# A change to a kernel

A Trainium2 kernel in raw Bass. Each change is traced through the code before it is run; then its result is given, and at the end why.

## The inputs

From the reference program:

~~~python
kernel_name = 'mk_gps_d1_gnn_r32_6e814c'
~~~

The reference program's inputs, by name, type and shape:

~~~text
x: float32 [3125, 256]
src: int32 [50000]
dst: int32 [50000]
L0_gnn_W: float32 [8, 256, 256]
L0_gnn_att_src: float32 [8, 256]
L0_gnn_att_dst: float32 [8, 256]
L0_gnn_bias_gat: float32 [8, 256]
L0_gnn_gate_weights: float32 [8]
L0_gnn_ln_gamma: float32 [256]
L0_gnn_ln_beta: float32 [256]
L0_gnn_Wo: float32 [256, 256]
L0_gnn_bo: float32 [256]
L0_mix_w_norm1: float32 [256]
L0_mix_w_qkv: float32 [256, 768]
L0_mix_w_out: float32 [256, 256]
L0_mix_b_out: float32 [256]
L0_mix_w_norm2: float32 [256]
L0_ffn_gate_w: float32 [256, 16]
L0_ffn_gate_b: float32 [16]
L0_ffn_w1: float32 [16, 256, 512]
L0_ffn_b1: float32 [16, 512]
L0_ffn_w2: float32 [16, 512, 256]
L0_ffn_b2: float32 [16, 256]
L0_ffn_gamma: float32 [256]
L0_ffn_beta: float32 [256]
~~~

## The kernel

This version passes the check below. Parts that the changes do not touch are left out, as marked.

~~~python
from contextlib import ExitStack
import concourse.bass as bass
from concourse import mybir
P = 128
N, D, H = 3125, 256, 8
KD = D // P
NT = -(-N // P)
NP = NT * P
LAST = N - (NT - 1) * P
NE = 50000
CHUNKS = -(-NE // P)
DW = P // H
WINDOWS = -(-N // DW)
STEPS = CHUNKS + WINDOWS - 1
G, HG = 16, 8
GROUPS = -(-STEPS // G)
SJ = -(-(GROUPS * G) // P)
SP_ = SJ * P
ONE, AS = D, D + 1
# ... lines 20 to 27 left out
HD = D // QH
E, F, FK = 16, 512, 512 // P
# ... lines 30 to 38 left out
AX = mybir.AxisListType
ds = bass.ds
class Count:
    def __init__(self, sem, n=1, base=0):
        self.sem, self.n, self.base = sem, n, base
# ... lines 44 to 49 left out
def wait(eng, count, t, k=None):
    v = count.at(t, k)
    if not isinstance(v, int) or v > 0:
        eng.wait_ge(count.sem, v)
# ... lines 54 to 74 left out
def tile(T, t, lo, hi):
    return T[:, t, lo:hi] if isinstance(t, int) else T[:, ds(t, 1), lo:hi].rearrange("p t f -> p (t f)")
# ... lines 77 to 82 left out
class Line:
    def __init__(self, sem):
        self.sem, self.n = sem, 0
# ... lines 86 to 88 left out
    def do(self, ins):
        ins.then_inc(self.sem, 1)
        self.n += 1
        self.eng.wait_ge(self.sem, self.n)
class Loads:
    def __init__(self, sem):
        self.sem, self.n = sem, 0
    def expect(self, n):
        self.n += n
    def wait(self, eng, but=0):
        eng.wait_ge(self.sem, 16 * (self.n - but))
def build(nc, a, out):
    with ExitStack() as top:
        def dram(name, shape, dt=F32):
            return nc.dram_tensor(name, shape, dt, kind="Internal").ap()
        def sb(name, shape, dt=F32, ctx=top):
            return ctx.enter_context(nc.sbuf_tensor(name, shape, dt))
        def ps(ctx, name, shape=(P, 512)):
            return ctx.enter_context(nc.psum_tensor(name, list(shape), F32))
        def sem(name):
            return top.enter_context(nc.semaphore(name))
# ... lines 110 to 114 left out
        cst = sb("cst", [P, 4 * P + 16 + SJ + 2 * NT + 1 + HG * H + 2 * E + 2 * P + G + 1])
        ident, tri, ones, same_win = (cst[:, i * P:(i + 1) * P] for i in range(4))
        o = 4 * P
        iota16, step_no = cst[:, o:o + 16], cst[:, o + 16:o + 16 + SJ]
        o += 16 + SJ
# ... lines 120 to 140 left out
        gw = sb("gw", [P, H], ctx=node_ctx)
        WoT = sb("WoT", [P, KD, D], ctx=node_ctx)
        gwb = sb("gwb", [P, D], ctx=node_ctx)
        bob = sb("bob", [P, D], ctx=node_ctx)
        ms = sb("ms", [P, NT], ctx=node_ctx)
        v_chain = Line(sem("v_chain"))
        consts = Loads(sem("consts_loaded"))
        moves = Loads(sem("sp_moved"))
        s_gate = sem("s_gate")
        edge_ctx = ExitStack()
        srcT = sb("srcT", [P, CHUNKS], U32, edge_ctx)
        step_tab = sb("step_tab", [1, SP_ // G, TAB], I32, edge_ctx)
        free_at = sb("free_at", [1, CHUNKS], I32, edge_ctx)
        step_chunk = dram("step_chunk", (2, SP_), I32)
        stepT = sb("stepT", [P, 4, SP_], ctx=edge_ctx)
        dlocT, lastT, keepT, joinT = (stepT[:, i, :] for i in range(4))
# ... lines 157 to 162 stand in the diff
            ends = sb("ends", [1, 3, C1], ctx=ctx)
            junk = sb("junk", [P, C1], ctx=ctx)
            may_go = sb("may_go", [1, CHUNKS], ctx=ctx)
            cs = sb("cs", [P, 6, SJ], ctx=ctx)
            cnt = sb("cnt", [P, 2], ctx=ctx)
            place_of = sb("place_of", [P, 2], ctx=ctx)
            by_tile = sb("by_tile", [P, 2, NT], ctx=ctx)
            gsd = sb("gsd", [P, SJ, P + 2], I32, ctx)
            turns = sb("turns", [P, SJ, P + 1], ctx=ctx)
            flags = sb("flags", [P, SJ, P + 1], ctx=ctx)
            sc = sb("sc", [P, 4, SJ], ctx=ctx)
            flagged = sem("flagged")
            tab = sb("tab", [P, SJ, 3, P], ctx=ctx)
# ... lines 176 to 185 left out
            gmx = sb("gmx", [P, 2], ctx=ctx)
# ... lines 187 to 192 left out
            xT = sb("xT", [P, 2, KD, P], ctx=ctx)
            ez = sb("ez", [P, 2, 2 * D], ctx=ctx)
            mz = sb("mz", [P, 2, 2 * D], ctx=ctx)
            qk = sb("qk", [P, 2, 2 * D], ctx=ctx)
            vv = sb("vv", [P, 2, KD, P + 1], ctx=ctx)
            pT = [ps(ctx, f"pT{c}") for c in range(2)]
            pQ = [ps(ctx, f"pQ{c}") for c in range(2)]
# ... lines 200 to 207 stand in the diff
            pj = [pT[0], pT[1], pQ[0], pQ[1], pV[0]]
            pw4 = [pQ[0], pQ[1], pV[0], pV[1]]
            ones_in, v_W, v_gw, v_stat = sem("ones_in"), sem("v_W"), sem("v_gw"), sem("v_stat")
            a_gw, a_rs = sem("a_gw"), sem("a_rs")
            normed, copied, xT_ps, xT_sb = (Count(sem(n)) for n in ("normed", "copied", "xT_ps", "xT_sb"))
            qkv_ps, elu_e, v_sb = Count(sem("qkv_ps")), Count(sem("elu_e")), Count(sem("v_sb"), 2)
            qk_sb, a_sb, kv_done = Count(sem("qk_sb"), 2), Count(sem("a_sb"), 2), Count(sem("kv_done"))
            qT_ps, qT_sb = Count(sem("qT_ps")), Count(sem("qT_sb"))
            with nc.Block() as block:
                @block.sync
                def _(sp):
                    sp.dma_start(cst[:, :], a["cst"][:, :]).then_inc(consts.sem, 16)
                    sp.dma_start(end_i[:, :], a["chunk_end"][:, :]).then_inc(consts.sem, 16)
                    sp.dma_start(ends[:, 2, :], a["chunk_no"][:, :]).then_inc(consts.sem, 16)
                    sp.dma_start(srcT[:, :], a["src_T"][:, :]).then_inc(consts.sem, 16)
                    consts.wait(sp)
                    for k in range(KD):
                        sp.dma_start(W[:, k, :, :], a["W"][:, k * P:(k + 1) * P, :].rearrange("h p d -> p h d")).then_inc(s_W, 16)
# ... lines 226 to 231 stand in the diff
                        sp.sem_inc(s_gate, 1)
                        wait(sp, copied, t)
                        sp.sem_inc(s_gate, 1)
                        sp.dma_start(row(node_rows, t), tile(xna, t, 0, RW)).then_inc(moves.sem, 16)
                    def store_flags(t, c, r):
                        if isinstance(t, int) and 7 <= t < 7 + SJ:
                            j = t - 7
# ... lines 239 to 243 left out
                    moves.expect(NT + 1 + SJ)
                    moves.wait(sp)
                @block.gpsimd
                def _(pool):
# ... lines 248 to 250 left out
                    for j in range(SJ):
                        pool.indirect_dma_start(gsd[:, j, :], None, a["dst_chunk"][:, :], at_row(rowc[:, 0, j:j + 1])).then_inc(s_gsd, 16)
                    pool.wait_ge(s_gsd, 16 * SJ)
                    with nc.allow_non_contiguous_dma(reason="a word of each step"):
                        pool.dma_start(step_chunk[0, :].rearrange("(p j) -> p j", j=SJ), rowc[:, 0, :].bitcast(I32)).then_inc(s_chunk_row, 16)
                        pool.dma_start(step_chunk[1, :].rearrange("(p j) -> p j", j=SJ), gsd[:, :, P + 1]).then_inc(s_chunk_row, 16)
# ... lines 257 to 259 left out
                def _(act):
                    consts.wait(act)
# ... lines 262 to 264 left out
                    act.dma_start(gw[:, :], a["gate_weights"].partition_broadcast(P)).then_inc(s_wq, 16)
# ... lines 266 to 289 left out
                    def vs(t, c, r):
                        wait(act, kv_done, t - 2)
                        act.sem_inc(s_gate, 1)
                        for g in range(KD):
                            act.activation(vv[:, c, g, 0:P], pV[c][:, g * P:(g + 1) * P], ACT.Copy, scale=col(rr, t)).then_inc(v_sb.sem, 1)
                    act.wait_ge(v_gw, 1)
                    act.activation(gw[:, :], gw[:, :], ACT.Exp, bias=gmx[:, 0:1], accum_out=gmx[:, 1:2]).then_inc(a_gw, 1)
                    act.wait_ge(v_stat, NT + 3)
                    def qTs(t, c, r):
                        wait(act, qT_ps, t)
                        act.activation(qT[:, :, t * P:(t + 1) * P] if isinstance(t, int) else qT[:, :, ds(t * P, P)],
                                       pq[:, 0:D].rearrange("p (k f) -> p k f", k=KD), ACT.Copy).then_inc(qT_sb.sem, 1)
                    pipeline(act, NT, [(3, qTs), (0, copies), (1, exps), (1, vs)])
                @block.tensor
                def _(pe):
                    consts.wait(pe)
                    pe.wait_ge(end_ready, 1)
                    pe.matmul(pE[:, 0:C1], ones[0:1, :], ends[:, 1, :], start=True, stop=True).then_inc(ends_ps, 1)
                    pe.matmul(pW[:, 0:C1], ones[0:1, :], ends[:, 0, :], start=True, stop=True).then_inc(ends_ps, 1)
# ... lines 309 to 322 left out
                    for j in range(2 * H):
                        k, h = j // H, j % H
                        pe.wait_ge(a_wq, j // 2 + 1)
                        for d in range(KD):
                            mm = pe.matmul(pq[:, 2 * j:2 * j + 2], WT[:, k, h, d, :], attT[:, d, h, :], start=(d == 0), stop=(d == KD - 1))
# ... lines 328 to 336 left out
                    def qkv(t, c, r):
# ... lines 338 to 344 left out
                        for k in range(KD):
                            pe.matmul(pV[c][:, 0:D], xT[:, c, k, :], wq[:, k, 2 * D:3 * D], start=(k == 0), stop=(k == KD - 1))
                        for k in range(KD):
                            mm = pe.matmul(pV[c][:, D:D + 2 * H], xT[:, c, k, :], V[:, k, :], start=(k == 0), stop=(k == KD - 1))
                        mm.then_inc(qkv_ps.sem, 1)
                    def kv(t, c, r):
# ... lines 351 to 353 left out
                        m = LAST if last else P
                        for g in range(KD):
                            mm = pe.matmul(pK[:, g, :], qk[0:m, c, D + g * P:D + (g + 1) * P], vv[0:m, c, g, :],
                                           start=first and g == 0, stop=last, skip_group_check=True)
                        mm.then_inc(kv_done.sem, 1)
                        wait(pe, qT_sb, t - 1)
                        for k in range(KD):
                            mm = pe.transpose(pq[:, k * P:(k + 1) * P], qk[:, c, k * P:(k + 1) * P], ident)
                        mm.then_inc(qT_ps.sem, 1)
                    pipeline(pe, NT, [(3, kv), (0, xTs), (1, qkv)])
                    wait(pe, a_sb, NT - 1)
                    for j in range(SJ):
                        pe.wait_ge(tabs, j + 1)
# ... lines 367 to 372 stand in the diff
                    dve.memset(eps[:, 0:1], LN_EPS)
                    dve.memset(eps[:, 1:2], RMS_EPS)
                    dve.memset(eps[:, 2:3], 0.0)
                    line.do(dve.memset(vv[:, :, :, P:P + 1], 1.0))
                    consts.wait(dve)
                    line.do(dve.tensor_scalar(end_i[:, :], end_i[:, :], 4, None, ALU.arith_shift_right))
                    line.do(dve.tensor_scalar(ends[:, 0, :], end_i[:, :], -1.0, float(WINDOWS - 1), ALU.mult, ALU.add))
# ... lines 380 to 382 left out
                    for j in range(SJ):
# ... lines 384 to 405 left out
                    for j in range(5):
                        dve.wait_ge(s_x[j], 16)
# ... lines 408 to 419 left out
                    line.do(dve.reciprocal(rs[:, :], rs[:, :]))
# ... lines 421 to 423 left out
                    dve.reciprocal(rr[:, :], rr[:, :]).then_inc(v_stat, 1)
                    dve.wait_ge(v_stat, NT + 3)
                    dve.wait_ge(s_wq, 48)
                    line.do(dve.tensor_reduce(gmx[:, 0:1], gw[:, :], AX.X, ALU.max))
                    dve.tensor_scalar(gmx[:, 0:1], gmx[:, 0:1], -1.0, None, ALU.mult).then_inc(v_gw, 1)
                    dve.wait_ge(steps_ps, 2)
                    dve.tensor_copy(V[:, :, :].rearrange("p k (i h) -> p k h i", i=2), pq[:, 0:4 * H].rearrange("p (k h i) -> p k h i", h=H, i=2)).then_inc(v_W, 1)
# ... lines 431 to 434 left out
                    def elu(t, c, r):
# ... lines 436 to 442 left out
                        dve.tensor_scalar(tile(xna, t, AS, AS + H), pV[c][:, D:D + H], 0.0, None, ALU.add).then_inc(a_sb.sem, 1)
                        dve.tensor_scalar(tile(ad, t, 0, H), pV[c][:, D + H:D + 2 * H], 0.0, None, ALU.add).then_inc(a_sb.sem, 1)
                    def flag_turns():
                        dve.wait_ge(s_gsd, 16 * SJ)
                        dve.memset(turns[:, :, P:P + 1], 1.0)
                        line.do(dve.tensor_tensor(turns[:, :, 0:P], gsd[:, :, 1:P + 1], gsd[:, :, 0:P], ALU.not_equal))
                    def flag_values():
                        dve.tensor_scalar(flags[:, :, :], turns[:, :, :], -BIG, None, ALU.mult).then_inc(flagged, 1)
                        line.do(dve.tensor_tensor(sc[:, 0, :], gsd[:, :, 1], cs[:, 3, :], ALU.subtract))
                    def step_codes():
# ... lines 453 to 455 left out
                    def step_joins():
# ... lines 457 to 459 left out
                    def step_planes(j):
                        def part():
                            dve.tensor_scalar(tab[:, j, 0, :], gsd[:, j, 1:P + 1], cs[:, 3, j:j + 1], None, ALU.subtract)
                            dve.tensor_scalar(tab[:, j, 1, :], ones, sc[:, 2, j:j + 1], None, ALU.mult)
                            dve.tensor_scalar(tab[:, j, 2, :], ones, sc[:, 3, j:j + 1], None, ALU.mult).then_inc(tabs, 1)
                        return part
                    def chunk_part(i, lo, hi):
                        def part():
                            dve.wait_ge(s_chunk_row, 48)
                            by_step = chunk_row[:, i, :].rearrange("o (q s j) -> o j q s", s=G, j=SJ)
                            for j in range(lo, hi):
                                g = slice(j * P // G, (j + 1) * P // G)
                                if i == 0:
                                    line.do(dve.tensor_scalar(step_tab[:, g, G], by_step[:, j, :, G - 1], 1.0, None, ALU.add))
# ... lines 474 to 488 stand in the diff
                        for b in range(P // HD):
                            s = slice(b * HD, (b + 1) * HD)
                            dve.tensor_copy(kvd[s, g, b * HD:(b + 1) * HD], pK[s, g, b * HD:(b + 1) * HD])
                            dve.tensor_copy(kvd[s, g, P + b:P + b + 1], pK[s, g, P:P + 1])
                    for j in range(SJ):
# ... lines 494 to 499 stand in the diff
        ad_step = dram("ad_step", (SP_, P))
        MW = HG * (H + 1)
        top_rows = dram("top_rows", (GROUPS * G, DW * MW + H + 1))
        with ExitStack() as ctx:
            gad = sb("gad", [P, SJ, P], ctx=ctx)
            adsd = sb("adsd", [P, SP_ // HG, H], ctx=ctx)
            s_gad = sem("s_gad")
            moves.expect(2)
# ... lines 508 to 517 left out
            after = sb("after", [P, P], ctx=ctx)
# ... lines 519 to 521 left out
            pick1 = sb("pick1", [P, G], ctx=ctx)
            car = sb("car", [P, V2, 1], ctx=ctx)
            shr = sb("shr", [P, V2, 2], ctx=ctx)
            shm = sb("shm", [P, V2, G], ctx=ctx)
            rsc = sb("rsc", [P, V2, G], ctx=ctx)
            pexp = sb("pexp", [P, V2, G, H], ctx=ctx)
            topl = sb("topl", [P, V2, G, H + 1], ctx=ctx)
            topd = sb("topd", [P, V2, 2, MW], ctx=ctx)
# ... lines 530 to 536 stand in the diff
            mm_ = sb("mm", [P, SJ, P], ctx=ctx)
            resetT = sb("resetT", [P, SP_], ctx=ctx)
            mall = flat[:, 0:SP_]
            mdT = flat[:, SP_:3 * SP_].rearrange("p (j d i h) -> p j d i h", d=DW, i=2, h=H)
            pM, pS, pC = ps(ctx, "pM"), ps(ctx, "pS"), ps(ctx, "pC")
            pO = [ps(ctx, f"pO{i}") for i in range(PB)]
            eq_ps, z_ps_ = pM[:, 0:2 * P], pM[:, 2 * P:3 * P]
            ex_ps, tl_ps, td_ps = pS[:, 0:P], pS[:, P:2 * P], pS[:, 2 * P:2 * P + 2 * MW]
# ... lines 545 to 551 stand in the diff
            sq = sb("sq", [P, D], ctx=ctx)
            hx = sb("hx", [P, 2, D], ctx=ctx)
# ... lines 554 to 563 stand in the diff
            fetched, as_in = sem("fetched"), Count(sem("as_in"))
            masks, eqT_ps, eqT_sb = qkv_ps.then(NT, 2), normed.then(NT), copied.then(NT)
            z_ps, z_low, z_sb, stat = elu_e.then(NT), Count(sem("z_low")), v_sb.then(NT), Count(sem("stat"), 9)
            lm_in, chain_ps, share, rs_ps = qk_sb.then(NT), a_sb.then(NT, 2), Count(sem("share"), 2), kv_done.then(NT)
            turned, p_in, tl_in = Count(sem("turned"), 2), Count(sem("p_in")), qT_ps.then(NT)
            td_in_ps, td_in = Count(sem("td_in_ps")), qT_sb.then(NT)
            pw_in, prod, acced, den_in = Count(sem("pw_in"), 2), Count(sem("prod"), G, 1 + AHEAD * G), Count(sem("acced"), G), Count(sem("den_in"))
            md_ps, md_sb = Count(sem("md_ps")), Count(sem("md_sb"))
            UPTO, CHAIN, AFTER, CARRY, TOP, LESS, SCALE, KEEP, LASTS = range(1, 10)
            def groups(stages):
                for tau in range(GROUPS + max(lag for lag, _ in stages)):
# ... lines 575 to 580 stand in the diff
                return T[:, g * G:(g + n) * G]
            def turns_of(k):
                return PARTS * 16 * (k // V3)
            adsd_moves = moves.n
            with nc.Block() as block:
                @block.gpsimd
                def _(pool):
                    for j in range(SJ):
# ... lines 589 to 603 left out
                def _(dve):
# ... lines 605 to 607 left out
                    dve.memset(ml[:, SJ - 1, :, :], 0.0)
                    line.do(dve.memset(co[:, 0:1], -BIG))
                    line.do(dve.memset(acc[:, V3 - 1, HG - 1, :], 0.0))
                    def mask_eq(g):
# ... lines 612 to 614 left out
                    def mask_ad(g):
# ... lines 616 to 637 left out
                    def max_carry(g):
# ... lines 639 to 642 left out
                    def max_top(g):
# ... lines 644 to 646 left out
                    def max_less(g):
                        wait(dve, stat, g, TOP)
                        dve.tensor_scalar(shr[:, g % V2, 0:1], car[:, g % V2, :], top_[:, g % V2, 0:1], 0.0, ALU.subtract, ALU.min).then_inc(stat.sem, 1)
                    def old_scale(g):
# ... lines 651 to 668 left out
                    def accumulate(s):
                        def stage(g):
                            k, n = 2 * g + s // HG, g * G + s
                            if s % HG == 0 and k >= V3:
                                dve.wait_ge(s_agg[k % V3], turns_of(k))
                                wait(dve, den_in, k - V3)
                            wait(dve, prod, g, s + 1)
                            if n:
                                dve.wait_ge(acced.sem, n)
                            if s == 0:
                                wait(dve, stat, g, KEEP)
                            before = acc[:, k % V3, s % HG - 1, 0:D + 1] if s % HG else acc[:, (k - 1) % V3, HG - 1, 0:D + 1]
# ... lines 681 to 700 stand in the diff
                            line.do(dve.tensor_scalar(resetT[:, :], resetT[:, :], -1.0, BIG, ALU.add, ALU.mult))
                    def heads(g):
                        if g == GROUPS - 1:
                            dve.wait_ge(s_top, 16 * (GROUPS + SJ))
                            line.do(dve.tensor_scalar(has[:, :, :], ml[:, :, :, H], -1.0, BIG, ALU.add, ALU.mult))
                            dve.tensor_tensor(mm_[:, :, :].rearrange("p j (d h) -> p j d h", h=H), ml[:, :, :, 0:H], has[:, :, :].unsqueeze(3).to_broadcast([P, SJ, DW, H]),
                                              ALU.add).then_inc(md_sb.sem, 1)
# ... lines 708 to 710 left out
                    def z_sum(t):
# ... lines 712 to 714 left out
                    def z_inverse(t):
                        wait(dve, on_sb, t, 1)
                        dve.reciprocal(rz[:, QH:2 * QH], rz[:, 0:QH]).then_inc(on_sb.sem, 1)
                    @node_tile
                    def divide(t):
                        wait(dve, on_sb, t, 2)
                        for g in range(KD):
                            ins = dve.tensor_tensor(on[:, g * P:(g + 1) * P].rearrange("p (b m) -> p b m", m=HD), z_of[:, g, 0:P].rearrange("p (b m) -> p b m", m=HD),
# ... lines 723 to 729 stand in the diff
                        s = slice(j * 4 * P, min((j + 1) * 4 * P, SP_))
                        before = mall[:, 4 * P - 1:4 * P] if j else -BIG
                        ins = dve.tensor_tensor_scan(mall[:, s], resetT[:, s], (pM, pX)[j][:, 0:s.stop - s.start], before, ALU.add, ALU.max)
                        if j:
                            ins.then_inc(md_sb.sem, 1)
                        else:
                            line.do(ins)
                    for i in (1, 0):
                        wait(dve, md_ps, 2 - i)
                        for j in range(2):
                            n = slice(j * 4, min((j + 1) * 4, SJ))
                            ins = dve.tensor_copy(mdT[:, n, :, i, :], pO[2 - 2 * i + j][:, 0:(n.stop - n.start) * P].rearrange("p (j d h) -> p j d h", d=DW, h=H))
                        ins.then_inc(md_sb.sem, 1)
                @block.scalar
                def _(act):
                    def copy_as(g):
# ... lines 746 to 751 left out
                        for s in range(G):
                            ins = act.activation(asb[:, g % V2, s, :], rows[:, ds(at[s], 1), AS:AS + H].rearrange("p c h -> p (c h)"), ACT.Copy)
                        ins.then_inc(as_in.sem, 1)
# ... lines 755 to 784 left out
                    def keep_den(i):
                        def stage(g):
                            k = 2 * g + i
                            wait(act, acced, g, (i + 1) * HG)
                            act.activation(dall[:, k * HG:(k + 1) * HG], acc[:, k % V3, :, D], ACT.Copy).then_inc(den_in.sem, 1)
# ... lines 790 to 804 left out
                    groups([(1, mean_square), (1, copy_h), (1, fifth), (1, last_flags), (1, last_max), (3, keep_den(0)), (3, keep_den(1)), (1, shrink), (1, exps), (0, copy_eq),
                            (1, copy_top), (0, copy_on), (0, copy_as)])
                @block.tensor
                def _(pe):
                    pe.sem_inc(prod.sem, 1)
                    def eq_turn(g):
# ... lines 811 to 815 left out
                    def scores(g):
# ... lines 817 to 823 left out
                    def last_heads(g):
# ... lines 825 to 827 left out
                    def carries(g):
                        wait(pe, stat, g, CHAIN)
                        pe.matmul(car_ps, same_head[0:H, :], co[:, g * G:g * G + G], start=True, stop=True).then_inc(chain_ps.sem, 1)
                    def turn_back(g):
# ... lines 832 to 847 left out
                    def product(lo, hi):
                        def stage(g):
                            for s in range(lo, hi):
                                n = g * G + s
                                if s % 4 == 0:
                                    at[:] = nc.values_load_multi_w_load_instructions(step_tab[0:1, g, s:s + 4], engines=(mybir.EngineType.PE,), min_val=0, max_val=RING - 1,
                                                                                  skip_runtime_bounds_check_because="a chunk's slot")[1]
                                    if s % HG == 0:
                                        wait(pe, pw_in, g, s // HG + 1)
                                        pe.sem_inc(s_gate, 1)
                                if n >= PB:
                                    pe.wait_ge(acced.sem, n - PB + 1)
                                    pe.sem_inc(s_gate, 1)
                                pe.matmul(pO[n % PB][:, 0:D + 1], pw[:, s // HG, s % HG, :], rows[:, ds(at[s % 4], 1), 0:D + 1].rearrange("p c f -> p (c f)"),
                                          start=True, stop=True).then_inc(prod.sem, 1)
                        return 2, stage
                    consts.wait(pe)
                    @node_tile
                    def num(t):
# ... lines 867 to 875 left out
                        mm.then_inc(onT_ps.sem, 1)
                    @node_tile
                    def out_proj(t):
                        wait(pe, onT_sb, t)
                        for k in range(KD):
                            pe.matmul(pX[:, 0:D], onT[:, k, :], wo[:, k, :], start=(k == 0), stop=False)
                        pe.matmul(pX[:, 0:D], ones[0:1, :], mbo[0:1, :], start=False, stop=False)
# ... lines 883 to 896 stand in the diff
                    wait(pe, eqT_sb, GROUPS - 1)
                    wait(pe, md_sb, 0)
                    for j in range(SJ):
                        mm = pe.transpose((pM, pX)[j // 4][:, j % 4 * P:(j % 4 + 1) * P], mm_[:, j, :], ident)
                    mm.then_inc(md_ps.sem, 1)
                    wait(pe, acced, GROUPS - 1)
                    for i in (1, 0):
                        wait(pe, md_sb, 1 - i) if i == 0 else wait(pe, den_in, 2 * GROUPS - 1)
                        for j in range(SJ):
                            mm = pe.transpose(pO[2 - 2 * i + j // 4][:, j % 4 * P:(j % 4 + 1) * P], (mall, dall)[i][:, j * P:(j + 1) * P], ident)
# ... lines 907 to 919 stand in the diff
                        sp.dma_start(row(mix_rows, t), hx[:, t % 2, :]).then_inc(s_x2[t % 2], 16)
                    sp.wait_ge(s_gad, 16 * SJ)
                    sp.dma_start(ad_step.rearrange("(j p) n -> p j n", p=P), gad[:, :, :]).then_inc(moves.sem, 16)
                    moves.wait(sp, 1)
                    sp.dma_start(adsd[:, :, :], ad_step.rearrange("(g s) (d h) -> (s d) g h", s=HG, h=H)).then_inc(moves.sem, 16)
                    def load_flags(g):
                        wait(sp, stat, g - V2, TOP)
                        sp.dma_start(flg[:, g % V2, :], flag_rows[g * G * H:(g + 1) * G * H, :]).then_inc(s_flg[g % V2], 16)
                    def store(i):
                        def stage(g):
                            k = 2 * g + i
                            for q in range(PARTS):
                                wait(sp, acced, g, i * HG + (q + 1) * HP)
                                sp.dma_start(agg_rows[k * HG + q * HP:k * HG + (q + 1) * HP, :, :].rearrange("s p f -> p s f"),
                                             acc[:, k % V3, q * HP:(q + 1) * HP, 0:D]).then_inc(s_agg[k % V3], 16)
# ... lines 935 to 940 left out
                    def load_tops(g):
                        if g == GROUPS - 1:
                            sp.wait_ge(s_top, 16 * GROUPS)
                            for j in range(SJ):
                                n = min(P, GROUPS * G - j * P)
                                sp.dma_start(ml[0:n, j, :, :], tops[j * P:j * P + n, :, :]).then_inc(s_top, 16)
                    groups([(0, load_flags), (2, load_tops), (1, store_x2), (2, store(0)), (1, store_top), (2, store(1))])
# ... lines 948 to 950 left out
                    moves.expect(1)
# ... lines 952 to 955 left out
        edge_ctx.close()
# ... lines 957 to 959 left out
        with ExitStack() as ctx:
# ... lines 961 to 964 left out
            consts.expect(1)
# ... lines 966 to 970 left out
            AG = sb("AG", [P, 2, H, D], ctx=ctx)
# ... lines 972 to 981 left out
            both = sb("both", [P, 2, E], ctx=ctx)
# ... lines 983 to 993 left out
            consts.expect(3 + KD)
# ... lines 995 to 1008 left out
            with nc.Block() as block:
                @block.sync
                def _(sp):
                    sp.dma_start(wn2[:, :], a["mix_w_norm2"].partition_broadcast(P)).then_inc(consts.sem, 16)
                    sp.wait_ge(s_mdw, 32)
                    sp.dma_start(md_win.rearrange("(j p d) m -> p j (d m)", p=P, d=DW), mdw[:, :, :]).then_inc(moves.sem, 16)
                    moves.expect(1)
                    moves.wait(sp)
                    sp.dma_start(mdg[:, :, :, :], md_win[0:NP, :].rearrange("(t p) (i h) -> p t i h", p=P, h=H)).then_inc(moves.sem, 16)
                    moves.expect(1)
                    for k in range(KD):
                        sp.dma_start(W[:, k, :, :], a["W"][:, k * P:(k + 1) * P, :].rearrange("h p d -> p h d")).then_inc(consts.sem, 16)
                    sp.dma_start(betb[:, :], a["ffn_beta"].partition_broadcast(P)).then_inc(consts.sem, 16)
                    sp.dma_start(gtw[:, :, :], a["ffn_gate_w"].rearrange("(k p) n -> p k n", p=P)).then_inc(consts.sem, 16)
                    sp.dma_start(gtb[:, :], a["ffn_gate_b"].partition_broadcast(P)).then_inc(consts.sem, 16)
# ... lines 1024 to 1035 left out
                def _(pool):
# ... lines 1037 to 1046 left out
                    def with_bias(t, c, r):
                        wait(pool, r_sum, t - 2)
                        pool.sem_inc(s_gate, 1)
                        pool.tensor_tensor(xg[:, c, :], tile(xna, t, 0, D), gwb[:, :], ALU.add).then_inc(xg_in.sem, 1)
                    def with_x(t, c, r):
                        if isinstance(t, int) and t == 0:
                            consts.wait(pool)
# ... lines 1054 to 1056 left out
                        pool.tensor_tensor(xt[:, c, :], xt[:, c, :], bob[:, :], ALU.add).then_inc(x_sum.sem, 1)
# ... lines 1058 to 1078 left out
                def _(act):
# ... lines 1080 to 1091 left out
                    def own_rows(t, c, r):
# ... lines 1093 to 1095 left out
                        for h in range(H):
                            ins = act.activation(own[:, c, h, :], tile(xna, t, 0, D), ACT.Copy, scale=al[:, 1, t, h:h + 1] if isinstance(t, int) else al[:, 1, ds(t, 1), h:h + 1].rearrange("p t h -> p (t h)"))
                        ins.then_inc(own_in.sem, 1)
# ... lines 1099 to 1132 left out
                def _(pe):
                    consts.wait(pe)
# ... lines 1135 to 1142 left out
                    def weigh(lo, hi):
                        def stage(t, c, r):
                            if lo == 0:
                                wait(pe, r_sum, t - 1)
                            for i in range(lo, hi):
# ... lines 1148 to 1151 left out
                            if hi == 4:
# ... lines 1153 to 1160 left out
                    def project(t, c, r):
                        wait(pe, nT_sb, t)
                        wait(pe, y_sum, t - 1)
                        for k in range(KD):
                            mm = pe.matmul(pG[:, 0:D], nT[:, c, k, :], WoT[:, k, :], start=(k == 0), stop=(k == KD - 1))
# ... lines 1166 to 1173 left out
                    def rank(t, c, r):
# ... lines 1175 to 1178 left out
                        pe.matmul(pY[:, D + 2 * E:D + 3 * E], ones, both[:, c, :], start=True, stop=True).then_inc(rank_ps.sem, 1)
# ... lines 1180 to 1186 left out
                def _(dve):
                    def neighbours(lo, hi):
                        def stage(t, c, r):
                            if lo == 0:
                                dve.wait_ge(s_AG[c], (r + 1) * 16)
                                wait(dve, own_in, t)
                            for h in range(lo, hi):
                                ins = dve.scalar_tensor_tensor(out=own[:, c, h, :], in0=AG[:, c, h, :], scalar=al[:, 0, t, h:h + 1] if isinstance(t, int) else al[:, 0, ds(t, 1), h:h + 1].rearrange("p t h -> p (t h)"),
                                                               in1=own[:, c, h, :], op0=ALU.mult, op1=ALU.add)
                            if hi == H:
                                ins.then_inc(agg_in.sem, 1)
# ... lines 1198 to 1225 left out
                    def inverse(i, counts):
                        def stage(t, c, r):
                            wait(dve, counts[2], t)
                            dve.reciprocal(st[:, c, i, 7:8], st[:, c, i, 7:8]).then_inc(counts[3].sem, 1)
# ... lines 1230 to 1243 left out
                    def top(i):
                        def stage(t, c, r):
# ... lines 1246 to 1252 left out
                            if step == 0:
                                ins = dve.tensor_reduce(value(k), lgt[:, c, k, :], AX.X, ALU.max)
                            elif step == 1:
                                ins = dve.scalar_tensor_tensor(out=tk[:, c, 0, :], in0=lgt[:, c, k, :], scalar=value(k), in1=from_end, op0=ALU.is_equal, op1=ALU.mult)
                            elif step == 2:
                                ins = dve.tensor_reduce(last[:, c, k:k + 1], tk[:, c, 0, :], AX.X, ALU.max)
                            elif step == 3:
                                ins = dve.tensor_scalar(one_hot(k), from_end, last[:, c, k:k + 1], None, ALU.is_equal)
                            elif k == 0:
                                ins = dve.scalar_tensor_tensor(out=lgt[:, c, 1, :], in0=one_hot(0), scalar=-3e38, in1=lgt[:, c, 0, :], op0=ALU.mult, op1=ALU.add)
                            else:
                                wait(dve, rank_ps, t - 1)
                                ins = dve.tensor_tensor(both[:, c, :], one_hot(0), one_hot(1), ALU.add)
                            ins.then_inc(picked.sem, 1)
                        return stage
                    def place(i):
                        def stage(t, c, r):
                            wait(dve, placed, t, i)
                            if i == 0:
                                wait(dve, rank_ps, t)
                                wait(dve, placed, t - 1)
                                ins = dve.tensor_tensor(tk[:, c, 1, :], pY[:, D + E:D + 2 * E], used[:, :], ALU.add)
                            elif i == 1:
                                ins = dve.tensor_tensor(used[:, :], pY[:, D + 2 * E:D + 3 * E], used[:, :], ALU.add)
                            elif i == 2:
                                ins = dve.tensor_tensor(prod2[:, c, :, :], tk[:, c, 1, :].unsqueeze(1).to_broadcast([P, 2, E]),
                                                        pick[:, c, 0:2 * E].rearrange("p (k e) -> p k e", k=2), ALU.mult)
                            elif i == 3:
                                ins = dve.tensor_reduce(pick[:, c, 2 * E:2 * E + 2], prod2[:, c, :, :], AX.X, ALU.add)
                            else:
                                if not isinstance(r, int) or r > 0:
                                    dve.wait_ge(s_scat[c], r * 32)
                                ins = dve.tensor_scalar(slot_x[:, c, :], pick[:, c, 2 * E:2 * E + 2], 0.0, None, ALU.add)
                            ins.then_inc(placed.sem, 1)
# ... lines 1287 to 1290 left out
                    dve.reciprocal(ms[:, :], ms[:, :]).then_inc(scale_in, 1)
# ... lines 1292 to 1300 left out
                    line.do(dve.reciprocal(es[:, 1, :, :], es[:, 0, :, :]))
                    line.do(dve.tensor_tensor(es[:, 1, :, :], es[:, 1, :, :], gw[:, :].unsqueeze(1).to_broadcast([P, NT, H]), ALU.mult))
# ... lines 1303 to 1328 left out
        with ExitStack() as ctx:
# ... lines 1330 to 1338 left out
            consts.expect(2)
            b2_in = sem("b2_in")
            moves.expect(E - len(range(2, E, 3)))
# ... lines 1342 to 1348 left out
            with nc.Block() as block:
                @block.sync
                def _(sp):
                    sp.dma_start(jn[:, :], a["tile_no"][:, :]).then_inc(consts.sem, 16)
                    sp.dma_start(b1[:, :, :], a["ffn_b1"][:, :, :]).then_inc(consts.sem, 16)
                    load_weights(sp, 0)
                    clear(sp, 0)
                    sp.dma_start(b2[:, :, :], a["ffn_b2"].partition_broadcast(P)).then_inc(b2_in, 16)
# ... lines 1357 to 1363 left out
                def _(dve):
# ... lines 1365 to 1371 left out
                    line.do(dve.tensor_tensor_scan(te[:, 1, :], ones[:, 0:E], te[:, 0, :], 0.0, ALU.mult, ALU.add))
# ... lines 1373 to 1375 left out
                    consts.wait(dve)
# ... lines 1377 to 1392 left out
                    line.do(dve.reciprocal(wts[:, 0, :], m[:, 1, :]))
# ... lines 1394 to 1399 left out
        with ExitStack() as ctx:
# ... lines 1401 to 1431 left out
            consts.expect(1)
# ... lines 1433 to 1437 left out
            with nc.Block() as block:
                @block.sync
                def _(sp):
# ... lines 1441 to 1451 left out
                    sp.dma_start(gb[:, :], a["ffn_gamma"].partition_broadcast(P)).then_inc(consts.sem, 16)
# ... lines 1453 to 1462 left out
                def _(act):
# ... lines 1464 to 1467 left out
                    def relu(j, c, r):
# ... lines 1469 to 1472 left out
                        for f in range(FK):
                            ins = act.activation(hT[:, c % 2, f, :], pH[c % 2][:, f * P:(f + 1) * P], ACT.Relu,
                                                 bias=b1[:, ds(e, 1), f:f + 1].rearrange("p e f -> p (e f)"))
                        ins.then_inc(he_sb.sem, 1)
# ... lines 1477 to 1507 left out
                def _(dve):
# ... lines 1509 to 1528 left out
                    consts.wait(dve)
# ... lines 1530 to 1546 left out
                    def inverse(t, c, r):
                        wait(dve, v_sd, t)
                        dve.reciprocal(sf[:, c, 7:8], sf[:, c, 7:8]).then_inc(v_inv.sem, 1)
# ... lines 1550 to 1574 left out
def constants():
# ... lines 1576 to 1581 left out
    parts = [np.eye(P), p[:, None] < p[None, :], np.ones((P, P)), same_window, np.tile(np.arange(16), (P, 1)),
             p[:, None] + P * np.arange(SJ)[None, :], window_in_tile, (p % DW)[:, None], same_step,
             np.tile(E - np.arange(E), (P, 1)), np.tile(PART * np.arange(E), (P, 1)),
             -np.eye(P), p[:, None] % H == p[None, :] % H, p[:, None] // H == np.arange(G)[None, :], (p // H + 1 + 2 * DW)[:, None]]
    return np.concatenate([np.asarray(x, np.float32) for x in parts], axis=1)
def lay_out(inputs):
# ... lines 1588 to 1600 left out
    for k in ("mix_w_norm1", "ln_gamma", "ln_beta"):
# ... lines 1602 to 1605 left out
    a["WoT"] = a.pop("Wo").T
# ... lines 1607 to 1618 left out
~~~

## The check

Each version is built for the chip and then run in the instruction-level simulator with its race detector on. The run must end, and the outputs must be finite and agree with the reference within bounds. A version can fail by a data race, a semaphore race, a deadlock, NaN or inf, wrong values, a read of memory that it has not written, or a refusal by the build. The simulator fills memory that was never written with NaN and refuses most reads of bytes that still belong to an earlier tile. The race detector takes semaphore waits and drains, with what follows from them, as order. Queue order serves between TensorE's matmuls and transposes, except in the row-tile case below; on another engine it does not order a compute instruction's write after an earlier compute instruction's read, whatever the distance. It also counts as data races, when nothing orders them, two engines on one PSUM bank and 32-partition quadrant, reads included; two matmuls from different row tiles of one tiling mode into one bank and quadrant; and two Pool instructions in which different Q7 cores both read or both write the same 16 partitions, the cores being counted from each operand's start partition. A wait on an engine's compute instruction covers its earlier compute instructions. Most reads of SBUF or PSUM bytes last written under another tensor's name are refused, padding included.

## Change 1, to the kernel above

~~~diff
--- before.py
+++ after.py
@@ -157,6 +157,7 @@
         firstT = sb("firstT", [P, SP_], ctx=edge_ctx)
         flag_rows = dram("flag_rows", (SP_ * H, P + 1))
         rowc = sb("rowc", [P, 2, SJ], U32, edge_ctx)
+        wo, mbo = sb("wo", [P, KD, D], ctx=edge_ctx), sb("mix_bo", [1, D], ctx=edge_ctx)
         with ExitStack() as ctx:
             C1 = CHUNKS - 1
             end_i = sb("end_i", [1, C1], I32, ctx)
@@ -200,8 +201,13 @@
             pV = [ps(ctx, f"pV{c}") for c in range(2)]
             pq = ps(ctx, "pq")
             pK = ps(ctx, "pK")[:, 0:KD * (P + 1)].rearrange("p (g n) -> p g n", g=KD)
+            bg = sb("bg", [P, H, D], ctx=ctx)
+            gam = sb("gam", [P, 2, KD], ctx=ctx)
+            betaR = sb("betaR", [P, KD, P], ctx=ctx)
+            v_cw, cw_ps = sem("v_cw"), sem("cw_ps")
             s_W, s_att, s_wq = sem("s_W"), sem("s_att"), sem("s_wq")
             consts.expect(4)
+            BIASES = 7
             WT_ps, a_wq = sem("WT_ps"), sem("a_wq")
             s_x = [sem(f"s_x{j}") for j in range(5)]
             pE, pW = pT[0], pT[1]
@@ -226,6 +232,14 @@
                     for j in range(5):
                         sp.dma_start(xna[:, 5 * j:5 * j + 5, 0:D],
                                      a["x"][5 * j * P:(5 * j + 5) * P, :].rearrange("(t p) f -> p t f", p=P)).then_inc(s_x[j], 16)
+                    sp.wait_ge(s_x[4], 16)
+                    sp.dma_start(bg[:, :, :], a["bias_gat"].partition_broadcast(P)).then_inc(consts.sem, 16)
+                    sp.dma_start(WoT[:, :, :], a["WoT"].rearrange("(k p) n -> p k n", p=P)).then_inc(consts.sem, 16)
+                    sp.dma_start(gam[:, 0, :], a["ln_gamma"][:, :]).then_inc(consts.sem, 16)
+                    sp.dma_start(gam[:, 1, :], a["ln_beta"][:, :]).then_inc(consts.sem, 16)
+                    sp.dma_start(bob[:, :], a["bo"].partition_broadcast(P)).then_inc(consts.sem, 16)
+                    sp.dma_start(wo[:, :, :], a["mix_w_out"].rearrange("(k p) n -> p k n", p=P)).then_inc(consts.sem, 16)
+                    sp.dma_start(mbo[:, :], a["mix_b_out"].partition_broadcast(1)).then_inc(consts.sem, 16)
                     sp.wait_ge(ones_in, 1)
                     def store(t, c, r):
                         wait(sp, a_sb, t)
@@ -367,6 +381,10 @@
                         for i, plane in enumerate((tab[:, j, 0, :], turns[:, j, 1:P + 1], tab[:, j, 1, :], tab[:, j, 2, :])):
                             mm = pe.transpose(pj[j][:, i * P:(i + 1) * P], plane, ident)
                         mm.then_inc(tabs_ps, 1)
+                    pe.wait_ge(v_cw, 1)
+                    for k in range(KD):
+                        mm = pe.matmul(pV[1][:, 0:D], betaR[:, k, :], WoT[:, k, :], start=(k == 0), stop=(k == KD - 1))
+                    mm.then_inc(cw_ps, 1)
                 @block.vector
                 def _(dve):
                     line = v_chain.on(dve)
@@ -474,15 +492,33 @@
                                 else:
                                     line.do(dve.tensor_copy(step_tab[:, g, 0:G], by_step[:, j, :, :]))
                         return part
-                    parts = [flag_turns, flag_values, step_codes, step_joins, *(step_planes(j) for j in range(SJ)), chunk_part(0, 0, SJ), chunk_part(1, 0, 3), chunk_part(1, 3, SJ)]
+                    def beta_rows():
+                        consts.wait(dve, -BIASES)
+                        for k in range(KD):
+                            ins = dve.tensor_scalar(betaR[:, k, :], ones, gam[:, 1, k:k + 1], None, ALU.mult)
+                        ins.then_inc(v_cw, 1)
+                    def bias_out():
+                        dve.wait_ge(cw_ps, 1)
+                        dve.tensor_tensor(bob[:, :], bob[:, :], pV[1][:, 0:D], ALU.add)
+                        for k in range(KD):
+                            dve.tensor_scalar(WoT[:, k, :], WoT[:, k, :], gam[:, 0, k:k + 1], None, ALU.mult)
+                    def gate_weights():
+                        dve.wait_ge(a_gw, 1)
+                        line.do(dve.reciprocal(gmx[:, 1:2], gmx[:, 1:2]))
+                        line.do(dve.tensor_scalar(gw[:, :], gw[:, :], gmx[:, 1:2], None, ALU.mult))
+                        line.do(dve.tensor_scalar(gwb[:, :], bg[:, 0, :], gw[:, 0:1], None, ALU.mult))
+                    def gated_bias(lo, hi):
+                        def part():
+                            for h in range(lo, hi):
+                                line.do(dve.scalar_tensor_tensor(out=gwb[:, :], in0=bg[:, h, :], scalar=gw[:, h:h + 1], in1=gwb[:, :], op0=ALU.mult, op1=ALU.add))
+                        return part
+                    parts = [flag_turns, flag_values, step_codes, step_joins, *(step_planes(j) for j in range(SJ)), chunk_part(0, 0, SJ), chunk_part(1, 0, 3), chunk_part(1, 3, SJ),
+                             beta_rows, gate_weights, gated_bias(1, 4), gated_bias(4, H)]
                     FIRST = 3
                     def tables(t, c, r):
                         if isinstance(t, int) and FIRST <= t < FIRST + len(parts):
                             parts[t - FIRST]()
                     pipeline(dve, NT, [(0, norm), (2, elu), (0, tables)], extra=FIRST + len(parts) - 2)
-                    dve.wait_ge(a_gw, 1)
-                    line.do(dve.reciprocal(gmx[:, 1:2], gmx[:, 1:2]))
-                    line.do(dve.tensor_scalar(gw[:, :], gw[:, :], gmx[:, 1:2], None, ALU.mult))
                     wait(dve, kv_done, NT - 1)
                     line.do(dve.memset(kvd[:, :, :], 0.0))
                     for g in range(KD):
@@ -494,6 +530,7 @@
                         dve.wait_ge(tabs_ps, j + 1)
                         s = slice(j * P, (j + 1) * P)
                         line.do(dve.tensor_copy(stepT[:, :, s], pj[j][:, :].rearrange("p (i n) -> p i n", i=4)))
+                    bias_out()
                     line.do(dve.tensor_scalar(firstT[:, :], keepT, slot_code, None, ALU.is_equal))
                     line.do(dve.scalar_tensor_tensor(out=keepT, in0=keepT, scalar=2.0 * DW, in1=firstT[:, :], op0=ALU.is_ge, op1=ALU.subtract))
         md_rows = dram("md_rows", (SP_ * DW, 2 * H))
@@ -530,7 +567,6 @@
             pw = sb("pw", [P, 2, HG, P], ctx=ctx)
             acc = sb("acc", [P, V3, HG, D + 2], ctx=ctx)
             dall = sb("dall", [P, SP_], ctx=ctx)
-            bg = acc[:, :, :, :].rearrange("p v s f -> p (v s f)")[:, 0:H * D].rearrange("p (h f) -> p h f", h=H)
             flat = rows[:, :, :].rearrange("p r f -> p (r f)")
             ml = sb("ml", [P, SJ, DW, H + 1], ctx=ctx)
             has = sb("has", [P, SJ, DW], ctx=ctx)
@@ -545,7 +581,6 @@
             rs_ps_, last_ps, car_ps = (pC[:, i * G:(i + 1) * G] for i in range(3))
             pX = ps(ctx, "pMix")
             mix_rows = dram("mix_rows", (NP, D))
-            wo, mbo = sb("wo", [P, KD, D], ctx=ctx), sb("mix_bo", [1, D], ctx=ctx)
             rz = sb("rz", [P, 2 * QH], ctx=ctx)
             on = sb("on", [P, D], ctx=ctx)
             onT = sb("onT", [P, KD, P], ctx=ctx)
@@ -554,10 +589,6 @@
             s_x2 = [sem(f"s_x2{c}") for c in range(2)]
             num_ps, on_sb, onT_ps, onT_sb, h_ps = Count(sem("num_ps")), Count(sem("on_sb"), 3), Count(sem("onT_ps")), Count(sem("onT_sb")), Count(sem("h_ps"))
             rms, mixed = Count(sem("rms")), Count(sem("mixed"))
-            gam = sb("gam", [P, 2, KD], ctx=ctx)
-            betaR = sb("betaR", [P, KD, P], ctx=ctx)
-            v_cw, cw_ps = sem("v_cw"), sem("cw_ps")
-            consts.expect(7)
             s_rows = [sem(f"s_rows{c}") for c in range(FLY)]
             s_flg, s_top = [sem(f"s_flg{c}") for c in range(V2)], sem("s_top")
             s_agg = [sem(f"s_agg{c}") for c in range(V3)]
@@ -575,6 +606,7 @@
                     for lag, stage in stages:
                         if 0 <= tau - lag < GROUPS:
                             stage(tau - lag)
+            consts.expect(BIASES)
             def node_tile(stage):
                 return lambda t: stage(t) if t < NT else None
             def steps_of(T, g, n=1):
@@ -681,20 +713,6 @@
                             dve.scalar_tensor_tensor(out=acc[:, k % V3, s % HG, 0:D + 1], in0=before, scalar=rsc[:, g % V2, s:s + 1],
                                                      in1=pO[n % PB][:, 0:D + 1], op0=ALU.mult, op1=ALU.add).then_inc(acced.sem, 1)
                         return 2, stage
-                    def bias_parts(g):
-                        if g:
-                            return
-                        consts.wait(dve)
-                        for k in range(KD):
-                            ins = dve.tensor_scalar(betaR[:, k, :], ones, gam[:, 1, k:k + 1], None, ALU.mult)
-                        ins.then_inc(v_cw, 1)
-                        line.do(dve.tensor_scalar(gwb[:, :], bg[:, 0, :], gw[:, 0:1], None, ALU.mult))
-                        for h in range(1, H):
-                            line.do(dve.scalar_tensor_tensor(out=gwb[:, :], in0=bg[:, h, :], scalar=gw[:, h:h + 1], in1=gwb[:, :], op0=ALU.mult, op1=ALU.add))
-                        dve.wait_ge(cw_ps, 1)
-                        dve.tensor_tensor(bob[:, :], bob[:, :], pO[0][:, 0:D], ALU.add).then_inc(v_cw, 1)
-                        for k in range(KD):
-                            dve.tensor_scalar(WoT[:, k, :], WoT[:, k, :], gam[:, 0, k:k + 1], None, ALU.mult)
                     def resets(g):
                         if g == GROUPS - 1:
                             line.do(dve.tensor_tensor(resetT[:, :], keepT, firstT[:, :], ALU.add))
@@ -723,7 +741,7 @@
                                                     rz[:, QH + g * 4:QH + g * 4 + 4].unsqueeze(2).to_broadcast([P, 4, HD]), ALU.mult)
                         ins.then_inc(on_sb.sem, 1)
                     groups([(2, spread(0)), (2, spread(1)), add[0], add[1], (1, leaky), (1, max_upto), add[2], add[3], (1, max_chain), (1, max_after), add[4], add[5],
-                            (1, max_carry), add[6], (1, max_top), (1, max_less), add[7], (0, z_sum), (0, mask_eq), (0, bias_parts), (0, z_inverse), add[8], (0, divide), (0, mask_ad), add[9], (1, old_scale), add[10],
+                            (1, max_carry), add[6], (1, max_top), (1, max_less), add[7], (0, z_sum), (0, mask_eq), (0, z_inverse), add[8], (0, divide), (0, mask_ad), add[9], (1, old_scale), add[10],
                             (1, old_keep), add[11], (1, top_lasts), *add[12:14], (2, resets), (2, heads), *add[14:]])
                     wait(dve, md_ps, 0)
                     for j in range(2):
@@ -883,14 +901,7 @@
                         pe.matmul(pX[:, 0:D], ident, tile(xna, t, 0, D), start=False, stop=True).then_inc(h_ps.sem, 1)
                     def fill(lo, hi):
                         return 0, lambda g: pe.sem_inc(prod.sem, hi - lo) if g < AHEAD else None
-                    def bias_out(g):
-                        if g:
-                            return
-                        pe.wait_ge(v_cw, 1)
-                        for k in range(KD):
-                            mm = pe.matmul(pO[0][:, 0:D], betaR[:, k, :], WoT[:, k, :], start=(k == 0), stop=(k == KD - 1))
-                        mm.then_inc(cw_ps, 1)
-                    groups([(1, out_proj), fill(0, 2), product(0, 2), (1, scores), fill(2, 5), product(2, 5), (1, last_heads), (0, num), fill(5, 7), product(5, 7), (1, carries), fill(7, 9), product(7, 9), (1, turn_back), (0, eq_turn), (0, bias_out),
+                    groups([(1, out_proj), fill(0, 2), product(0, 2), (1, scores), fill(2, 5), product(2, 5), (1, last_heads), (0, num), fill(5, 7), product(5, 7), (1, carries), fill(7, 9), product(7, 9), (1, turn_back), (0, eq_turn),
                             fill(9, 12), product(9, 12), (1, shares), fill(12, 14), product(12, 14), (1, tops), (0, turn), fill(14, 16), product(14, 16)])
                     wait(pe, mixed, NT - 1)
                     wait(pe, z_sb, GROUPS - 1)
@@ -907,13 +918,6 @@
                         mm.then_inc(md_ps.sem, 1)
                 @block.sync
                 def _(sp):
-                    sp.dma_start(bg[:, :, :], a["bias_gat"].partition_broadcast(P)).then_inc(consts.sem, 16)
-                    sp.dma_start(WoT[:, :, :], a["WoT"].rearrange("(k p) n -> p k n", p=P)).then_inc(consts.sem, 16)
-                    sp.dma_start(gam[:, 0, :], a["ln_gamma"][:, :]).then_inc(consts.sem, 16)
-                    sp.dma_start(gam[:, 1, :], a["ln_beta"][:, :]).then_inc(consts.sem, 16)
-                    sp.dma_start(bob[:, :], a["bo"].partition_broadcast(P)).then_inc(consts.sem, 16)
-                    sp.dma_start(wo[:, :, :], a["mix_w_out"].rearrange("(k p) n -> p k n", p=P)).then_inc(consts.sem, 16)
-                    sp.dma_start(mbo[:, :], a["mix_b_out"].partition_broadcast(1)).then_inc(consts.sem, 16)
                     @node_tile
                     def store_x2(t):
                         wait(sp, mixed, t)
~~~

### Trace

1. Hunks in order.
   - 157: `wo`, `mbo` move to `edge_ctx`.
   - 200: `bg`, `gam`, `betaR` and semaphores `v_cw`, `cw_ps` move to the first phase, plus `BIASES = 7`.
   - 226: SP waits on `s_x[4]`, then issues seven loads on `consts.sem`.
   - 367: PE writes `pV[1]` and increments `cw_ps`.
   - 474: DVE gains four table parts and `bias_out`. `parts` goes from 12 to 16, and the gate-weight lines move into a part.
   - 494: `bias_out()` is called after the `stepT` copies.
   - 530/545/554: the `bg` view of `acc` and the old allocations go.
   - 575: `consts.expect(BIASES)`.
   - 681/723/883/907: the second-phase parts, their stage entries and the seven loads go.

2. Constants: CHUNKS = 391, DW = 16, WINDOWS = 196, STEPS = 586, GROUPS = 37, SJ = 5, NT = 25. So `pj` holds `pT[0], pT[1], pQ[0], pQ[1], pV[0]`, one bank for each of the five `j`. `pV[1]` is not among them.

3. Can `consts.sem` be met by the wrong increments? In the first phase `consts.n` is 4, so `consts.wait` asks for 64. SP issues four loads and runs `consts.wait(sp)` before anything else, so the seven new loads start only when the value is already 64. An engine's wait for 64 is therefore met by the first four loads alone. `consts.wait(dve, -BIASES)` gives 16 * (4 + 7) = 176, the full total, which needs all eleven. The Trainium skill warns that a partial DMA count proves nothing about landed bytes; 176 is the full count. It also warns about two in-flight DMAs sharing a semaphore, but no threshold between 64 and 176 is used.

4. Does the later count agree? `consts.expect(BIASES)` stands before the second `nc.Block()` and after the first has closed, so n = 11 there and `consts.wait(pe)` asks for 176. The old `expect(7)` gave the same 11, so later expectations are unshifted.

5. Can SP stall? `sp.wait_ge(s_x[4], 16)` waits for SP's own last x load. The seven loads wait on no other engine. `ones_in` is waited for afterwards, and nothing new on the path to its increment is visible: DVE's wait for 176 sits at t = 15 of the pipeline and SP's loads come before that wait. No cycle.

6. Are the parts all called? They sit at t = FIRST + i, so t = 3..18: `beta_rows` at 15, `gate_weights` at 16, `gated_bias(1, 4)` at 17, `gated_bias(4, H)` at 18. They run only for integer t. `extra` was 3 + 12 - 2 = 13, and with largest lag 2 that reached 15 ticks, exactly t = 0..14. Now it is 17, which reaches 19 ticks, t = 0..18. The body of `pipeline` is left out, but the relation is the same. The remaining tiles fall from 10 (15..24) to 6 (19..24), and the two-slot parity of c is kept. The static `line.n` stays valid because the `line.do` calls are in unrolled trips.

7. `beta_rows` reads `gam[:, 1, k:k+1]` and `ones`. `gam` was written by two of the eleven loads and DVE has waited for 176. It writes fresh `betaR`, k = 0 and 1, and the second instruction increments `v_cw`. PE waits `v_cw >= 1`; that wait covers the k = 0 write. Through DVE's wait it also follows the `WoT` load PE reads. Closed by `pe.wait_ge(v_cw, 1)`.

8. `gate_weights` waits `a_gw >= 1`. ACT increments that after `act.wait_ge(v_gw, 1)`, before its pipeline, and DVE increments `v_gw` before its own pipeline. No cycle. The wait orders ACT's write of `gw` and its read of `gmx` before DVE's rewrites. The reciprocal, the scaling of `gw` and the first `gwb` each pass through `line.do`, so the read-after-write on DVE is semaphore-ordered, which the Trainium skill requires because a drain gap alone is no fence. `bg` landed under the 176 wait one part earlier. h = 1, 2, 3 and then 4..7 each read and write `gwb` behind the preceding `line.do`.

9. Is `pV[1]` free when PE writes it? Odd tiles use it, the last being t = 23.
   - DVE reads it in `elu`. PE has passed `wait(pe, a_sb, NT - 1)`, which covers both increments of tile 24 and so all earlier ones.
   - ACT reads it in `vs(23)`, incrementing `v_sb`. PE's `kv` reads the `vv` made there; its opening waits are left out (lines 351-353). In print, `vs(t)` precedes `kv(t)` by data, and all `kv` stages have been issued before the table transposes.
   - ACT's `copies` and `exps` bodies are left out. The printed buffers for them are the pT and pQ pairs and the `ez` buffers, and `elu` of the last tile depends on `exps` output.
   The printed lines show no open reader.

10. Bank conflict around the write? DVE may be copying `pj[4] = pV[0]` while PE writes `pV[1]`: two tensors of 512 fp32, two banks. `pT`, `pQ`, `pV` pairs, `pq` and `pK` are 8 banks, unchanged. DVE touches `pV[1]` only after `dve.wait_ge(cw_ps, 1)`. The group is start at k = 0 and stop at k = 1 over 256 columns, nothing else open in that bank.

11. `bias_out`: one PSUM input and one SBUF input, fp32 output in SBUF, legal for VectorE. `bob` landed under 176. `WoT` is rewritten in place after `cw_ps`, which PE's last matmul raises, so PE's reads are over. Each `WoT` write touches its own k and no DVE result is read. The following `line.do` on `firstT` waits on a later instruction and covers these.

12. Deadlock at the end? PE reaches the new wait after `tabs >= 5`, incremented by `step_planes` at t = 7..11. `v_cw` comes from t = 15. DVE then waits `kv_done`, `tabs_ps` and `cw_ps`, all raised by PE without needing DVE beyond its pipeline. No cycle.

13. Did a removed increment feed anyone? `v_cw` lost its second increment. It stood on DVE's read of `pO[0]`, which now has no bias use. The printed lines contain no wait for 2. Product n = 0 waits on `pw_in`, and the printed text gives it no tie to `v_cw`. Left-out lines are not judged.

14. Does `acc` lose an initial fill? `bg` overlaid its first 2048 elements with biases. At k = 0, s = 0, `before` is `acc[:, V3 - 1, HG - 1, 0:D + 1]`, which is memset to 0. Each later `before` is the preceding step's output, 257 columns written and read. `store` reads 0:D and `keep_den` reads D. Column D + 1 is not read, so nothing depended on the overlay. The old hazard of `bg` reads against `acc` writes is gone too.

15. Lifetimes: `wo` and `mbo` are loaded in phase one and read by `out_proj` in phase two. `edge_ctx.close()` comes after the second phase, and both tensors are allocated before the inner stack, so no other name takes their bytes. `WoT`, `bob`, `gwb` and `gw` live in `node_ctx`. `gam`, `betaR` and `bg` have no printed reader after phase one.

16. Space: phase one grows by 8192 + 16 + 1024 + 2048 + 1024 = 12304 bytes per partition. The full total cannot be formed because allocations are left out. The visible large ones, with guesses for `qT`, `xna`, `W`, `WT` and `wq`, come to roughly 175 KiB against about 208 KiB usable. Phase two shrinks, since `gam` and `betaR` leave and `bg` was only a view.

17. Weighing: no fault found. The riskiest new access is PE's write of `pV[1]`, closed by `wait(pe, a_sb, NT - 1)` together with the finished `kv` stages; next is DVE's in-place rewrite of `WoT`, closed by `dve.wait_ge(cw_ps, 1)`. Residual risk lies in the unseen `pipeline` body, a possible unseen `v_cw` wait and the space total. The forecast is that the version passes.

Verdict before the run: it passes the check (chance of passing: 88 in 100).

### Result

The version passed the check. It also gave the right result on a Trainium2 chip.

## Why change 1 passed

A near version failed with a data race:

~~~text
PsumBankConflict: PSUM bank conflict (core 0): Activation READ(pq) and the earlier PE WRITE(pq) both use PSUM bank 6, partitions 0-31, and nothing orders them: the earlier instruction is PE instruction #370 and engine Activation is only synchronized with PE instructions through #368.
Prior Instruction I-703 :  PE Matmult out=[dt.float32@pq_set+256:[[512, 128], [1, 256]]] in=[dt.float32@WoT_set+256:[[512, 128], [1, 256]], dt.float32@betaR_set+128:[[256, 128], [1, 128]]] start_tensor_calc=False stop_tensor_calc=True tile_size=(128, 128) tile_position=(0, 0)  update:S[cw_ps]++1
[cut]
~~~

From that version to this one:

~~~diff
--- before.py
+++ after.py
@@ -376,8 +376,4 @@
                         mm.then_inc(qT_ps.sem, 1)
                     pipeline(pe, NT, [(3, kv), (0, xTs), (1, qkv)])
-                    pe.wait_ge(v_cw, 1)
-                    for k in range(KD):
-                        mm = pe.matmul(pq[:, D:2 * D], betaR[:, k, :], WoT[:, k, :], start=(k == 0), stop=(k == KD - 1))
-                    mm.then_inc(cw_ps, 1)
                     wait(pe, a_sb, NT - 1)
                     for j in range(SJ):
@@ -386,4 +382,8 @@
                             mm = pe.transpose(pj[j][:, i * P:(i + 1) * P], plane, ident)
                         mm.then_inc(tabs_ps, 1)
+                    pe.wait_ge(v_cw, 1)
+                    for k in range(KD):
+                        mm = pe.matmul(pV[1][:, 0:D], betaR[:, k, :], WoT[:, k, :], start=(k == 0), stop=(k == KD - 1))
+                    mm.then_inc(cw_ps, 1)
                 @block.vector
                 def _(dve):
@@ -500,5 +500,5 @@
                     def bias_out():
                         dve.wait_ge(cw_ps, 1)
-                        dve.tensor_tensor(bob[:, :], bob[:, :], pq[:, D:2 * D], ALU.add)
+                        dve.tensor_tensor(bob[:, :], bob[:, :], pV[1][:, 0:D], ALU.add)
                         for k in range(KD):
                             dve.tensor_scalar(WoT[:, k, :], WoT[:, k, :], gam[:, 0, k:k + 1], None, ALU.mult)
@@ -520,5 +520,4 @@
                             parts[t - FIRST]()
                     pipeline(dve, NT, [(0, norm), (2, elu), (0, tables)], extra=FIRST + len(parts) - 2)
-                    bias_out()
                     wait(dve, kv_done, NT - 1)
                     line.do(dve.memset(kvd[:, :, :], 0.0))
@@ -532,4 +531,5 @@
                         s = slice(j * P, (j + 1) * P)
                         line.do(dve.tensor_copy(stepT[:, :, s], pj[j][:, :].rearrange("p (i n) -> p i n", i=4)))
+                    bias_out()
                     line.do(dve.tensor_scalar(firstT[:, :], keepT, slot_code, None, ALU.is_equal))
                     line.do(dve.scalar_tensor_tensor(out=keepT, in0=keepT, scalar=2.0 * DW, in1=firstT[:, :], op0=ALU.is_ge, op1=ALU.subtract))
~~~

The weak place is the bank that receives the `betaR` x `WoT` product while ACT is still draining the pipeline. The near version wrote `pq[:, D:2 * D]` straight after PE's pipeline. ACT's `qTs` for tile 24 reads `pq[:, 0:D]`, and PE's last wait for it, `wait(pe, qT_sb, t - 1)` in `kv`, covers only tile 23.

The message fits. ACT's READ(pq) is synchronized with PE only through #368, likely the last transpose that `qTs` waits for through `qT_ps`. PE's WRITE(pq), #370, updates `cw_ps`. The columns are disjoint, but the rule, from the check and the Trainium skill's PSUM page, goes by bank and quadrant.

This version writes `pV[1]`, last used by odd tile 23, after `wait(pe, a_sb, NT - 1)`. That wait covers DVE's `elu` reads. ACT's `vs` reads precede the `kv` matmuls that consume `vv`; the opening waits of `kv` are not printed. `pj` leaves `pV[1]` out, and DVE reads the result only after `dve.wait_ge(cw_ps, 1)`. No PE write to `pq` follows the last transposes in this block, so `qTs(24)` may run late without harm.

The trace in hindsight. The forecast was right. Step 9 decided it, with step 10: the last odd tile is 23, `wait(pe, a_sb, NT - 1)` covers DVE, and `pV[0]` and `pV[1]` are separate banks. Recounted: 12 then 16 parts, 15 then 19 static ticks, 64 and 176 on `consts.sem`, 12304 bytes of growth, 8 PSUM banks. Step 6 rested on the left-out `pipeline` body, step 9 on the left-out waits of `kv` and the bodies of `copies` and `exps`, and step 16's 175 KiB on a guess. The pass settles for the check the space doubt and the doubt about an unseen `v_cw` wait. The trace never named `qTs(24)` on `pq`, the hazard that the choice of bank avoids.

To carry over. When a matmul is added behind a software pipeline, list every engine's last-tile access to the whole PSUM bank, not just to the columns, and check that the writer has waited for tile NT - 1 rather than for the `t - 1` that the loop's own wait gives.
